# A change to a kernel

A Trainium2 kernel in raw Bass. Each change is traced through the code before it is run; then its result is given, and at the end why.

## The inputs

From the reference program:

~~~python
kernel_name = 'mk_adj_resnorm_d2_adj_r2_0a8c50'
~~~

The reference program's inputs, by name, type and shape:

~~~text
x: float32 [8, 1024, 512]
adj: float32 [8, 1024, 1024]
L0_gnn_mean_relation: float32 [4]
L0_gnn_precision_relation: float32 [4]
L0_gnn_W: float32 [4, 128, 512]
L1_gnn_router_w: float32 [512, 4]
L1_gnn_router_b: float32 [4]
L1_gnn_expert_w: float32 [4, 512, 512]
L1_gnn_bn_gamma: float32 [4, 512]
L1_gnn_bn_beta: float32 [4, 512]
~~~

## The kernel

This version passes the check below. Parts that the changes do not touch are left out, as marked.

~~~python
from contextlib import ExitStack
import concourse.bass as bass
from concourse import mybir
ALU = mybir.AluOpType
ACT = mybir.ActivationFunctionType
F32 = mybir.dt.float32
F16 = mybir.dt.float16
I32 = mybir.dt.int32
AX_X = mybir.AxisListType.X
P = 128
LN_EPS = 1e-5
BN_EPS = 1e-5
SUM_SCALE = 2.0 ** 60
X_SCALE = 2.0 ** 4
W0_SCALE = 2.0 ** 8
ADJ_SCALE = 2.0 ** 10
X1_SCALE = 2.0 ** 8
OUT_EPS = LN_EPS * X1_SCALE ** 2
Z_SCALE = 2.0
W_SCALE = 2.0 ** 8
SOLO = 2
OTHERS = (0, 1, 3)
COLUMN = {0: 0, 1: 1, 3: 2, 2: 3}
ADJ_RING = 3
X_RING = 10
RING = 6
Z_LAG = 9
O_LAG = 13
def wait(eng, sem, value):
    if value > 0:
        eng.wait_ge(sem, value)
def gnn_program(nc, x, adj, mean_rel, prec_rel, w0, router_w, router_b, expert_w, gamma, beta, x1_spill,
                out_spill, w_planes, out):
    NB, NR, D = x.shape
    NK = mean_rel.shape[0]
    E = expert_w.shape[0]
    T = NR // P
    C = D // P
    G = 4
    HALF = NR // 2
    TILES = NB * T
    KW = D // NK
    LAST = TILES + O_LAG + 2
    KEPT = TILES - O_LAG - 1
    assert KEPT == TILES - 2 * T + 2
    assert T == 8 and C == 4 and NK == 4 and HALF == 512 and KW == P and E == 4
    with ExitStack() as ctx:
        def sb(name, shape, dt=F32):
            return ctx.enter_context(nc.sbuf_tensor(name, shape, dt))
        def sem(name):
            return ctx.enter_context(nc.semaphore(name))
        def sems(name, n):
            return [sem(f"{name}{i}") for i in range(n)]
        adj_in = sb("adj_in", [P, ADJ_RING, NR])
        x_in = sb("x_in", [P, X_RING, D])
        adjT = sb("adjT", [P, 2, 2, T, NR], F16)
        x1p = sb("x1p", [P, 2, 2, T, D], F16)
        w_sel = sb("w_sel", [P, 2, C, D], F16)
        w0T = sb("w0T", [P, 2, C, D], F16)
        x_turn = sb("x_turn", [P, 2, 2, 2, C, P], F16)
        adj_cut = sb("adj_cut", [P, 2, 2, NR], F16)
        wgt = sb("wgt", [P, 2, NK - 1, NR])
        zT = sb("zT", [P, 2, 2, C, HALF], F16)
        o_stage = sb("o_stage", [P, 2, HALF])
        ident = sb("ident", [P, P])
        ones = sb("ones", [1, P])
        ones_h = sb("ones_h", [P, 2], F16)
        neg_mu = sb("neg_mu", [P, NK])
        two_var = sb("two_var", [P, NK])
        root = sb("root", [P, NK])
        spread_of = sb("spread_of", [P, NK])
        eps = sb("eps", [P, 3])
        minus_half = sb("minus_half", [P, T])
# ... lines 74 to 103 left out
        ps_t = ctx.enter_context(nc.psum_tensor("ps_t", [P, 2, 512], F32))
        ps_z = ctx.enter_context(nc.psum_tensor("ps_z", [P, 2, 512], F32))
        ps_h = ctx.enter_context(nc.psum_tensor("ps_h", [P, 2, 512], F32))
        ps_o = ctx.enter_context(nc.psum_tensor("ps_o", [P, 512], F32))
        ps_s = ctx.enter_context(nc.psum_tensor("ps_s", [P, 512], F32))
# ... lines 109 to 115 left out
        gauss_landed, router_landed, bn_landed = sem("gauss_landed"), sem("router_landed"), sem("bn_landed")
        pe_h, pe_z, pe_o = (sem(f"pe_{k}") for k in ("h", "z", "o"))
        pe_mean, pe_score, pe_w0, pe_hot, pe_back = (sem(f"pe_{k}") for k in ("mean", "score", "w0", "hot", "back"))
        act_sq, act_w, act_solo = (sem(f"act_{k}") for k in ("sq", "w", "solo"))
# ... lines 120 to 126 left out
            sem(f"dve_{k}") for k in ("tot", "ws", "rest", "y", "stat", "mv"))
        dve_z, dve_ostat, dve_omv, dve_sumT = (sem(f"dve_{k}") for k in ("z", "ostat", "omv", "sumT"))
        dve_routing, dve_route = sem("dve_routing"), sem("dve_route")
        pool_alpha, pool_gauss = sem("pool_alpha"), sem("pool_gauss")
        dve_w0, dve_wlo, dve_bn = sem("dve_w0"), sem("dve_wlo"), sem("dve_bn")
        dve_y2, dve_stat2, dve_mv2 = (sem(f"dve_{k}") for k in ("y2", "stat2", "mv2"))
        act_whi, pool_const, pool_nmr = sem("act_whi"), sem("pool_const"), sem("pool_nmr")
        pool_half, pool_var, pool_rstd = sem("pool_half"), sem("pool_var"), sem("pool_rstd")
        pool_as, pool_ah, pool_al = (sem(f"pool_{k}") for k in ("as", "ah", "al"))
        pool_xs, pool_xh, pool_xl = (sem(f"pool_{k}") for k in ("xs", "xh", "xl"))
        pool_neg, pool_x1, pool_1h, pool_1l = (sem(f"pool_{k}") for k in ("neg", "x1", "1h", "1l"))
        o_back, x1_back, y_stored = (sems(name, RING) for name in ("o_back", "x1_back", "y_stored"))
        xT, x_cut = x_turn[:, 0], x_turn[:, 1]
        def flat(tensor, names):
            return tensor.rearrange(f"p {names} -> p ({names})")
        PART = T * D // 2
        wgt_flat = flat(wgt[:], "a k n")
        adjT_flat = flat(adjT[:], "a h t n").bitcast(F32)
        x1p_flat = flat(x1p[:], "a h t n").bitcast(F32)
        zT_flat = flat(zT[:], "a h c n").bitcast(F32)
        def part(whole, i, at=0):
            return whole[:, at + i * PART:at + (i + 1) * PART]
        def parts(whole, i):
            return [part(whole, i), part(whole, i + 1)]
        r_mv = adj_in[:, 2, 0:8 * T].rearrange("p (i t s) -> p i t s", i=4, s=2)
        r_neg, r_std, r_nmr, r_lnv = (adj_in[:, 2, k * 4 * T:(k + 1) * 4 * T].rearrange("p (i t) -> p i t", i=4) for k in (2, 3, 4, 5))
        FIRST_KEPT = (TILES - T) % X_RING
        assert FIRST_KEPT + G == X_RING
        o_areas = [parts(wgt_flat, 1),
                   [part(wgt_flat, 0), flat(adj_cut[:], "a h n").bitcast(F32)],
                   [flat(x_turn[:], "s a h c n").bitcast(F32), flat(w0T[:], "a c n").bitcast(F32)],
                   parts(adjT_flat, 2),
                   parts(adjT_flat, 4),
                   [part(x1p_flat, 3), flat(w_sel[:], "a c n").bitcast(F32)]]
        y_areas = [None,
                   parts(adjT_flat, 0),
                   parts(x1p_flat, 0),
                   [part(flat(adj_in[:], "a n"), 0), part(x1p_flat, 2)],
                   parts(adjT_flat, 6),
                   parts(zT_flat, 0)]
        o_buf = [[h.rearrange("p (a c n) -> p a c n", a=2, c=C // 2) for h in o] for o in o_areas]
        y_buf = [[x_in[:, FIRST_KEPT:X_RING, :], x_in[:, 0:G, :]]] + [
            [h.rearrange("p (t n) -> p t n", t=G) for h in y] for y in y_areas[1:] + o_areas[2:4]]
        bn_a = o_stage[:, 1, 0:2 * NB * C * E]
        def o_chunk(i, k):
            return o_buf[i][k // 2][:, :, k % 2, :]
        def o_part(i, k, half, columns=slice(0, HALF)):
            return o_buf[i][k // 2][:, half, k % 2, columns]
        def o_rows(n, k, t):
            half, at = t // G, t % G
            return o_part(n % RING, k, half, slice(at * P, (at + 1) * P) if n == 0 else slice(at, HALF, G))
        def rows_of(x, n):
            return x.rearrange("b (g t p) n -> b g p t n" if n == 0 else "b (g p t) n -> b g p t n", g=2, p=P)[batch_of(n)]
        o_lines = out_spill.rearrange("b w r -> b (w r)").rearrange("b (h p a c n) -> b h p a c n", h=2, p=P, a=2, c=C // 2)
        def y_row(i, t):
            return y_buf[i][t // G][:, t % G, :]
        early_in = flat(adjT[:, 1], "h t n").bitcast(F32).rearrange("p (e n) -> p e n", e=E)
        late_in = flat(w_sel[:], "a c n").bitcast(F32)
        plane_buf = [flat(x1p[:, 1], "h t n").rearrange("p (e a n) -> p e a n", e=2, a=2),
                     flat(zT[:], "a h c n").rearrange("p (e a n) -> p e a n", e=2, a=2)]
        def planes(e):
            return plane_buf[e // 2][:, e % 2]
        def expert_in(e):
            return early_in[:, e, :] if e < E - 1 else late_in
        def expert_half(i):
            return i // 2, slice(i % 2 * C * D // 2, (i % 2 + 1) * C * D // 2)
        w0_banks = [ps_z[:, 0, :], ps_z[:, 1, :], ps_o[:], ps_s[:]]
        w0_in = wgt_flat[:, 3 * NR:3 * NR + NK * D].rearrange("p (k d) -> p k d", k=NK)
        ps_y = [ps_t[:, 0, :], ps_t[:, 1, :], ps_h[:, 0, :], ps_h[:, 1, :]]
        def batch_of(n):
            return NB - 1 - n if n < 2 else n - 2
        def landed(sems_, n):
            return sems_[n % RING], n // RING * 32 + (32 if n % RING else 0)
        END_ROWS = NB * T - G
        def even_rows(j):
            return (j + 1) // 2 if j <= END_ROWS else END_ROWS // 2 + j - END_ROWS
        def is_even(j):
            return j % 2 == 0 or j >= END_ROWS
        BY_POOL = (2, 5)
        DVE_COLS, ACT_COLS = slice(0, 2 * P), slice(2 * P, HALF)
        def affine_done(n):
            if n in BY_POOL:
                return pool_affine, C * (BY_POOL.index(n) + 2)
            return act_affine, C * (n + 1 - sum(m < n for m in BY_POOL))
        def landed_o(n):
            return o_back[n % RING], 32 if n < RING else 64 + (32 if n % RING else 0)
        def std_group(n, half):
            return n + 1 + (half if n == 0 else 1) + (half if n == NB - 1 else 0)
        def second_bank(u):
            return u > KEPT + 2 and u % 2 == 1
        FLUSH = TILES - T + Z_LAG
        def z_unit(n):
            if n <= Z_LAG + 2:
                return ((), (0,), (1, 2))[n - Z_LAG] if n >= Z_LAG else ()
            return range(n - Z_LAG, min(TILES, n - Z_LAG + 1))
        def o_units(n):
            u = n - O_LAG
            if n == FLUSH:
                return range(u, TILES - T)
            if FLUSH < n < TILES - T + O_LAG:
                return range(0)
            return range(max(0, u), min(TILES, u + 1))
        def z_ahead_of_o(n):
            return z_taken_first(n) or (n - O_LAG) % T == 0
        def z_taken_first(n):
            return n in (FLUSH - 1, TILES - 1 + Z_LAG)
        def ps_out(u):
            return ps_t[:, 0, :] if second_bank(u) else ps_o[:]
        def out_unit(u):
            half, k = u % T // G, u % G
            if u >= KEPT:
                return o_part(0 if u // T == NB - 1 else 1, k, half)
            return o_stage[:, k % 2, :]
        BN_VAR, BN_DONE, BN_ALL = 16, 21, 23
        block = ctx.enter_context(nc.Block())
        @block.sync
        def _(sp):
# ... lines 244 to 246 left out
            def load_adj(m):
                wait(sp, act_solo, m - ADJ_RING + 1)
                sp.dma_start(adj_in[:, m % ADJ_RING, :], adj_tiles[m]).then_inc(adj_landed[m % ADJ_RING], 16)
            def load_x(m):
                if m >= X_RING:
                    pair = (m - X_RING) // 2
                    sp.wait_ge(x1_stored[pair % 5], 16 * (pair // 5 + 1))
                    sp.wait_ge(pool_1l, m - X_RING + 1)
                sp.dma_start(x_in[:, m % X_RING, :], x_tiles[m]).then_inc(x_landed[m % X_RING], 16)
            def turn_adj(m):
                b, t = m // T, m % T
                if m == T:
                    sp.wait_ge(dve_wlo, 2 * (E - 1))
                if t == 0:
                    wait(sp, pe_z, (b - 2) * T + G)
                if t == G:
                    wait(sp, pe_z, (b - 2) * T + T)
                sp.wait_ge(pool_al, m + 1)
                sp.dma_start_transpose(adjT[:, b % 2, :, :, t * P:(t + 1) * P].rearrange("p h t n -> p (h t) n"),
                                       flat(adj_cut[:, m % 2], "h n")).then_inc(adj_turned[m % 2], 16)
            def turn_x(m):
                wait(sp, pe_h, m - 1)
                sp.wait_ge(pool_xl, m + 1)
                sp.dma_start_transpose(xT[:, m % 2].rearrange("p h c n -> p (h c) n"),
                                       flat(x_cut[:, m % 2], "h c n")).then_inc(x_turned[m % 2], 16)
            def load_expert(e):
                sp.dma_start(expert_in(e).rearrange("p (c k) -> p c k", c=C),
                             expert_w.rearrange("e (c p) k -> e p c k", p=P)[e]).then_inc(experts_landed[e], 16)
            def fetch_o(n):
                i, b = n % RING, batch_of(n)
                if n == 1:
                    sp.wait_ge(dve_ws, NK * (TILES - 1))
                    for k in range(2):
                        sp.wait_ge(o_stored[k], KEPT // 2 * 16)
                        sp.dma_start(o_part(i, k, 0), o_lines[b, 0, :, 0, k, :]).then_inc(o_back[i], 16)
                elif 1 < n < NB:
                    if n == 2:
                        sp.wait_ge(pe_h, TILES)
                    elif n == 3:
                        sp.wait_ge(pe_z, TILES - T)
                    elif n == 4:
                        sp.wait_ge(pe_z, TILES)
                    elif n == 5:
                        sp.wait_ge(pe_o, TILES)
                    for k in range(2):
                        sp.wait_ge(o_stored[k], (b + 1) * T * 8)
                    if n >= RING:
                        for half in range(2):
                            sp.wait_ge(pe_back, (n - RING) * T + (half + 1) * G)
                            for h in range(2):
                                sp.dma_start(o_buf[i][h][:, half], o_lines[b, h, :, half]).then_inc(o_back[i], 16)
                        return
                    for h in range(2):
                        sp.dma_start(o_buf[i][h], o_lines[b, h]).then_inc(o_back[i], 16)
            def store_y(n):
                for g in range(2):
                    dst = rows_of(out, n)[g]
                    if n == NB - 1 and g == 1:
                        sp.wait_ge(dve_out, G // 2)
                        sp.dma_start(dst[:, 0:G // 2], y_buf[n][g][:, 0:G // 2]).then_inc(y_stored[n % RING], 16)
                        sp.wait_ge(act_out, G + G // 2)
                        sp.dma_start(dst[:, G // 2:G], y_buf[n][g][:, G // 2:G]).then_inc(y_stored[n % RING], 16)
                        continue
                    if n == NB - 2 and g == 1:
                        sp.wait_ge(act_out, G)
                    else:
                        sp.wait_ge(pool_out, n * T + (g + 1) * G - (G if n == NB - 1 else 0))
                    sp.dma_start(dst, y_buf[n][g]).then_inc(y_stored[n % RING], 16)
            def fetch_x1(n):
                i, b = n % RING, batch_of(n)
                if n >= RING:
                    sp.wait_ge(pe_back, (n - RING + 3) * T)
                elif n == 5:
                    sp.wait_ge(pe_o, TILES)
                elif n == 3:
                    sp.wait_ge(act_solo, TILES)
                elif n in (1, 2):
                    sp.wait_ge(pe_z, TILES - T)
                for pair in range(b * G, (b + 1) * G):
                    sp.wait_ge(x1_stored[pair % 5], 16 * (pair // 5 + 1))
                for g in range(2):
                    if n == 3 and g == 1:
                        sp.wait_ge(pe_z, TILES)
                    src = rows_of(x1_spill, n)[g]
                    sp.dma_start(y_buf[n][g], src).then_inc(x1_back[i], 16)
            sp.dma_start(two_var[:], prec_rel.rearrange("(o k) -> o k", o=1).broadcast_to([P, NK])).then_inc(gauss_landed, 16)
            load_adj(0)
            load_x(0)
            sp.dma_start(w0_in, w0.rearrange("n o d -> o n d")).then_inc(w0_landed, 16)
            load_adj(1)
            load_x(1)
            load_x(2)
            load_expert(0)
            turn_adj(0)
            turn_x(0)
            sp.dma_start(rw[:], router_w.rearrange("(c p) e -> p c e", p=P)).then_inc(router_landed, 16)
            sp.dma_start(rb[:], router_b.rearrange("(o e) -> o e", o=1)).then_inc(router_landed, 16)
            turn_x(1)
            for n in range(LAST):
                b, u = n // T, n - O_LAG
                if n % 2 == 0 and 0 <= n - 4 < TILES - T:
                    pair = (n - 4) // 2
                    sp.wait_ge(pool_x1, 2 * pair + 2)
                    at = 2 * pair % X_RING
                    sp.dma_start(x1_pairs[pair], x_in[:, at:at + 2, :]).then_inc(x1_stored[pair % 5], 16)
                if n + 2 < TILES:
                    load_adj(n + 2)
                if n + 3 < TILES:
                    load_x(n + 3)
                if u % T == 0 and 0 <= u < TILES:
                    m = u // T
                    if m == NB - 1:
                        for i in range(1, 3):
                            fetch_o(i)
                            fetch_x1(i)
                        fetch_o(3)
                    sp.wait_ge(dve_route, m + 1)
                    wait(sp, pe_o, u)
                    if u == 0:
                        sp.wait_ge(planes_stored, 16 * E)
                    e = sp.value_load(sc_int[0:1, m % 2:m % 2 + 1], min_val=0, max_val=E - 1)
                    sp.dma_start(w_sel[:], w_planes[e]).then_inc(w_landed, 16)
                if n in (3, 5, 7, 9):
                    e = (n - 3) // 2
                    sp.wait_ge(dve_wlo, 2 * e + 2)
                    sp.dma_start(w_planes[e].rearrange("p a c k -> p a (c k)"), planes(e)).then_inc(planes_stored, 16)
                if n + 1 < TILES:
                    turn_adj(n + 1)
                if 0 <= u - 1 < KEPT:
                    half, k = (u - 1) % T // G, (u - 1) % G
                    sp.wait_ge(act_o, u)
                    dst = o_lines[(u - 1) // T, k // 2, :, half, k % 2, :]
                    sp.dma_start(dst, o_stage[:, k % 2, :]).then_inc(o_stored[k % 2], 16)
                if n + 2 < TILES:
                    turn_x(n + 2)
                if n in (0, 2, 4):
                    load_expert(n // 2 + 1)
                if n == 7:
                    with nc.allow_non_contiguous_dma("two small transposed tables"):
                        for k in range(C):
                            sp.dma_start(gamT[:, :, k], gamma[:, k * P:(k + 1) * P].rearrange("e p -> p e")).then_inc(bn_landed, 16)
                            sp.dma_start(betT[:, :, k], beta[:, k * P:(k + 1) * P].rearrange("e p -> p e")).then_inc(bn_landed, 16)
            fetch_x1(3)
            for n in range(4, RING):
                fetch_o(n)
                fetch_x1(n)
            fetch_o(6)
            store_y(0)
            fetch_o(7)
            store_y(1)
            fetch_x1(6)
            store_y(2)
            fetch_x1(7)
            for n in range(3, NB):
                store_y(n)
            for i in range(RING):
                sp.wait_ge(y_stored[i], len(range(i, NB, RING)) * 32 + (16 if i == (NB - 1) % RING else 0))
        @block.gpsimd
        def _(pool):
            g = nc.gpsimd
            def cut_adj(m):
                tile, cut = adj_in[:, m % ADJ_RING, :], adj_cut[:, m % 2]
                pool.wait_ge(adj_landed[m % ADJ_RING], 16 * (m // ADJ_RING + 1))
                if m == 0:
                    pool.wait_ge(dve_as, 1)
                else:
                    g.tensor_scalar(tile, tile, ADJ_SCALE, 1.0, ALU.mult, ALU.mult).then_inc(pool_as, 1)
                    pool.wait_ge(pool_as, m)
                wait(pool, adj_turned[m % 2], 16 * (m // 2))
                g.tensor_scalar(cut[:, 0, :], tile, 1.0, 1.0, ALU.mult, ALU.mult).then_inc(pool_ah, 1)
                pool.wait_ge(pool_ah, m + 1)
                g.tensor_tensor(cut[:, 1, :], tile, cut[:, 0, :], ALU.subtract).then_inc(pool_al, 1)
            def cut_x(m):
                tile, cut = x_in[:, m % X_RING, :], x_cut[:, m % 2].rearrange("p h c n -> p h (c n)")
                pool.wait_ge(x_landed[m % X_RING], 16 * (m // X_RING + 1))
                g.tensor_scalar(tile, tile, X_SCALE, 1.0, ALU.mult, ALU.mult).then_inc(pool_xs, 1)
                pool.wait_ge(pool_xs, m + 1)
                wait(pool, x_turned[m % 2], 16 * (m // 2))
                g.tensor_scalar(cut[:, 0, :], tile, 1.0, 1.0, ALU.mult, ALU.mult).then_inc(pool_xh, 1)
                pool.wait_ge(pool_xh, m + 1)
                g.tensor_tensor(cut[:, 1, :], tile, cut[:, 0, :], ALU.subtract).then_inc(pool_xl, 1)
            def norm_pair(p):
# ... lines 429 to 437 left out
                for m in (2 * p, 2 * p + 1):
# ... lines 439 to 443 left out
                    if t == 0:
                        wait(pool, pe_z, (b - 1) * T)
                        if b == 1:
                            pool.wait_ge(planes_stored, 16 * E)
# ... lines 448 to 470 left out
            for n in range(TILES + 4):
                if n + 1 < TILES:
                    cut_adj(n + 1)
                if n + 2 < TILES:
                    cut_x(n + 2)
                if n % 2 == 1 and 0 <= n - 3 < TILES:
                    norm_pair((n - 3) // 2)
            smalls = [0]
            def minus_mean(n, first, last):
                at, even, odd = n % 4, slice(first, last, 2), slice(first + 1, last, 2)
                pool.wait_ge(dve_mv2, even_rows(n * T + last))
                g.tensor_scalar(r_neg[:, at, even], r_mv[:, at, even, 0], -1.0, 1.0, ALU.mult, ALU.mult).then_inc(pool_small, 1)
                pool.wait_ge(dve_y2, n * T + last)
                g.tensor_scalar(r_neg[:, at, odd], r_mv[:, at, odd, 0], -1.0 / D, 1.0, ALU.mult, ALU.mult).then_inc(pool_small, 1)
                smalls[0] += 2
                pool.wait_ge(pool_small, smalls[0])
            def minus_mean_over_std(n, first, last):
                at, rows = n % 4, slice(first, last)
                g.tensor_tensor(r_nmr[:, at, rows], r_neg[:, at, rows], r_std[:, at, rows], ALU.mult).then_inc(pool_nmr, 1)
            def norm_rows(n, rows):
                for t in rows:
                    row = y_row(n, t)
                    g.tensor_scalar(row, row, r_neg[:, n % 4, t:t + 1], r_std[:, n % 4, t:t + 1],
                                    ALU.add, ALU.mult).then_inc(pool_out, 1)
            def affine(n):
                i, b = n % RING, batch_of(n)
                for k in range(C):
                    block = o_part(i, k, 1) if n == 0 else o_chunk(i, k)
                    g.tensor_scalar(block, block, b_sb[:, b, k:k + 1],
                                    b_sb[:, b, C + k:C + k + 1], ALU.mult, ALU.add).then_inc(pool_affine, 1)
# ... lines 501 to 525 left out
        def _(act):
# ... lines 527 to 530 left out
            def load_spread(k):
                act.reg_load(spread[k], spread_of[0:1, k:k + 1].bitcast(I32))
            def square(n, k, to):
                s.activation(to, adj_in[:, n % ADJ_RING, :], ACT.Square, bias=neg_mu[:, k:k + 1],
                             scale=spread[k]).then_inc(act_sq, 1)
            def weigh_others(n):
                act.wait_ge(act_sq, NK * n + NK - 1)
                w = flat(wgt[:, n % 2], "k n")
                s.activation(w, w, ACT.Exp, scale=-1.0).then_inc(act_w, 1)
            def weigh_solo(n):
                act.wait_ge(act_sq, NK * n + NK)
                wait(act, dve_ws, NK * n - 1)
                s.activation(tot, adj_in[:, n % ADJ_RING, :], ACT.Exp, scale=-1.0).then_inc(act_solo, 1)
            def sum_reciprocal(m):
                act.wait_ge(dve_tot, 3 * m + 3)
                s.activation(tot, tot, ACT.Ln, scale=SUM_SCALE).then_inc(act_ln, 1)
                act.wait_ge(act_ln, m + 1)
                s.activation(tot, tot, ACT.Exp, scale=-1.0).then_inc(act_rec, 1)
            def take_z(n):
                for u in z_unit(n):
                    half, k = u % T // G, u % G
                    act.wait_ge(pe_z, u + 1)
                    if k == 0:
                        wait(act, pe_o, u - G)
                    if u == 0:
                        act.wait_ge(planes_stored, 16 * E)
                    s.activation(zT[:, 0, half, k, :], ps_z[:, u % 2, :], ACT.Copy,
                                 scale=Z_SCALE / (ADJ_SCALE * X1_SCALE)).then_inc(act_z, 1)
            def take_o(n):
                for u in o_units(n):
                    k = u % G
                    act.wait_ge(pe_o, u + 1)
                    if u >= KEPT:
                        act.wait_ge(dve_ws, NK * (TILES if u // T == NB - 1 else TILES - 1))
                        for j in range(2):
                            act.wait_ge(adj_turned[j], 16 * TILES // 2)
                    else:
                        wait(act, o_stored[k % 2], u // 2 * 16)
                        wait(act, dve_ostat, u - 1)
                    if u == TILES - 1:
                        act.wait_ge(dve_ostat, TILES)
                    s.activation(out_unit(u), ps_out(u), ACT.Copy).then_inc(act_o, 1)
            for n in range(LAST):
                if n < TILES:
                    wait(act, pool_as, n)
                    wait(act, dve_ws, NK * (n - 1))
                    if n == 1:
                        act.wait_ge(pe_w0, C)
                    if n == 0:
                        act.wait_ge(dve_as, 1)
                        act.wait_ge(pool_gauss, 2)
                    for j, k in enumerate(OTHERS):
                        if n == 0:
                            load_spread(k)
                        square(n, k, wgt[:, n % 2, j, :])
                if 1 <= n <= 2 * E:
                    e, part_ = expert_half(n - 1)
                    act.wait_ge(experts_landed[e], 16)
                    s.activation(planes(e)[:, 0, part_], expert_in(e)[:, part_], ACT.Copy, scale=W_SCALE).then_inc(act_whi, 1)
                if z_taken_first(n - 1):
                    take_z(n - 1)
                take_o(n - 1)
                if not z_taken_first(n - 1):
                    take_z(n - 1)
                if 0 <= n - 1 < TILES:
                    sum_reciprocal(n - 1)
                if n < TILES:
                    weigh_others(n)
                    act.wait_ge(pool_al, n + 1)
                    if n == 0:
                        load_spread(SOLO)
                    square(n, SOLO, adj_in[:, n % ADJ_RING, :])
                    weigh_solo(n)
                if n == 0:
                    for c in range(C):
                        act.wait_ge(pe_w0, c + 1)
                        s.activation(w0T[:, 0, c, :], w0_banks[c], ACT.Copy, scale=W0_SCALE).then_inc(act_w0, 1)
            act.wait_ge(dve_bn, BN_VAR)
            s.activation(e_lnv[:], e_sq[:], ACT.Ln, bias=eps_bn).then_inc(act_bn, 1)
            act.wait_ge(act_bn, 1)
            s.activation(e_sb[:, :, 0:C], e_lnv[:], ACT.Exp, scale=-0.5).then_inc(act_bn, 1)
            act.wait_ge(dve_bn, BN_DONE)
            def affine(n, chunks):
                i, b = n % RING, batch_of(n)
                if n == 1:
                    act.wait_ge(dve_bn, BN_ALL)
                if n < 2:
                    act.wait_ge(act_o, TILES)
                if n > 0:
                    act.wait_ge(*landed_o(n))
                for k in chunks:
                    block = o_part(i, k, 0, ACT_COLS) if n == 0 else o_chunk(i, k)
                    s.activation(block, block, ACT.Identity,
                                 bias=b_sb[:, b, C + k:C + k + 1], scale=b_sb[:, b, k:k + 1]).then_inc(act_affine, 1)
            def odd_squares(n, h):
                for t in (h * G + 1, h * G + 3):
                    k = n * G + t // 2
                    act.wait_ge(dve_y2, n * T + t + 1)
                    wait(act, act_ssq, k - 1)
                    s.activation(ps_z[:, k % 2, :], y_row(n, t), ACT.Square, bias=r_mv[:, n % 4, t, 0:1],
                                 scale=-float(D), accum_out=r_mv[:, n % 4, t, 1:2]).then_inc(act_ssq, 1)
            def norm(n, rows):
                for t in rows:
                    row = y_row(n, t)
                    s.activation(row, row, ACT.Identity, bias=r_nmr[:, n % 4, t:t + 1],
                                 scale=r_std[:, n % 4, t:t + 1]).then_inc(act_out, 1)
            lns = [0]
            def inverse_std(n, first, last):
                at = n % 4
                groups = [(slice(first, last), 1.0)]
                if n * T + last <= END_ROWS:
                    groups = [(slice(first, last, 2), 1.0), (slice(first + 1, last, 2), float(D) ** -3)]
                    act.wait_ge(act_ssq, n * G + last // 2)
                act.wait_ge(dve_mv2, even_rows(n * T + last))
                for rows, scale in groups:
                    s.activation(r_lnv[:, at, rows], r_mv[:, at, rows, 1], ACT.Ln, bias=eps_out, scale=scale).then_inc(act_lnv, 1)
                lns[0] += len(groups)
                act.wait_ge(act_lnv, lns[0])
                s.activation(r_std[:, at, first:last], r_lnv[:, at, first:last], ACT.Exp, scale=-0.5).then_inc(act_std, 1)
# ... lines 650 to 653 left out
            for n in range(2, NB + 1):
                ahead = n + 1 < NB and n + 1 not in BY_POOL
                if ahead:
                    affine(n + 1, (0, 1))
# ... lines 658 to 670 left out
        def _(dve):
# ... lines 672 to 678 left out
            def split_w0():
                for c in range(C):
                    dve.wait_ge(act_w0, c + 1)
                    v.scalar_tensor_tensor(out=w0T[:, 1, c, :], in0=w0_banks[c], scalar=W0_SCALE, in1=w0T[:, 0, c, :],
                                           op0=ALU.mult, op1=ALU.subtract).then_inc(dve_w0, 1)
                dve.wait_ge(router_landed, 32)
                dve.wait_ge(pool_const, 3)
                v.tensor_scalar(iota_f[:], iota_i[:], 1.0 / E, None, ALU.mult).then_inc(dve_w0, 1)
                dve.wait_ge(dve_w0, C)
                v.tensor_scalar(sc_place, iota_i[:], 1.0 / E, None, ALU.mult).then_inc(dve_w0, 1)
            done = [0]
            def then(ins):
                done[0] += 1
                ins.then_inc(dve_bn, 1)
                dve.wait_ge(dve_bn, done[0])
            def expert_shares():
                dve.wait_ge(pe_hot, 1)
                then(v.tensor_copy(hot[:], ps_s[:, 64:64 + NB * E].rearrange("p (b e) -> p b e", b=NB)))
                then(v.tensor_reduce(e_cnt[:], hot[:].rearrange("p b e -> p e b"), AX_X, ALU.add))
                then(v.tensor_scalar(e_cnt[:], e_cnt[:], 1.0 / NR, None, ALU.max))
                then(v.reciprocal(e_cnt[:], e_cnt[:]))
                for b in range(NB):
                    last = v.tensor_tensor(hot_part[:, b, :], hot[:, b, :], e_cnt[:], ALU.mult)
                then(last)
                dve.wait_ge(bn_landed, 16 * 2 * C)
                v.tensor_scalar(betT[:], betT[:], X1_SCALE, None, ALU.mult)
                then(v.tensor_scalar(gamT[:], gamT[:], X1_SCALE, None, ALU.mult))
# ... lines 706 to 720 left out
            def route(n, k):
# ... lines 722 to 724 left out
                if k == 0:
                    dve.wait_ge(pe_score, b + 1)
                    step = v.scalar_tensor_tensor(out=sc, in0=ps_s[0:1, 8:8 + E], scalar=1.0 / (NR * X1_SCALE),
                                                  in1=rb[:], op0=ALU.mult, op1=ALU.add)
                else:
# ... lines 730 to 743 left out
            def low_z(u):
                dve.wait_ge(act_z, u + 1)
                half, k = u % T // G, u % G
                v.scalar_tensor_tensor(out=zT[:, 1, half, k, :], in0=ps_z[:, u % 2, :],
                                       scalar=Z_SCALE / (ADJ_SCALE * X1_SCALE), in1=zT[:, 0, half, k, :],
                                       op0=ALU.mult, op1=ALU.subtract).then_inc(dve_z, 1)
            def y_stats(m):
                dve.wait_ge(dve_y, m + 1)
                v.bn_stats(y_stat[:, m % 2, :], x_in[:, m % X_RING, :]).then_inc(dve_stat, 1)
            def y_mean_var(m):
                dve.wait_ge(dve_stat, m + 1)
                wait(dve, pool_x1, m // 2 * 2 - 2)
                v.memset(pad, 0.0)
                v.bn_aggr(y_mv[:, m // 2 % 2, m % 2, :], y_stat[:, m % 2, :]).then_inc(dve_mv, 1)
            def o_stats(u):
                b, half, k = u // T, u % T // G, u % G
                if u == TILES - 1:
                    dve.wait_ge(pe_o, u + 1)
                else:
                    dve.wait_ge(act_o, u + 1)
                v.bn_stats(o_stat[:, b % 2, k, half, :], ps_out(u) if u == TILES - 1 else out_unit(u)).then_inc(dve_ostat, 1)
                chunks = range(C) if k == 3 else ()
                if b == NB - 1:
                    chunks = (k,)
                if half == 1 and chunks:
                    dve.wait_ge(dve_ostat, u + 1)
                    v.memset(pad, 0.0)
# ... lines 771 to 774 left out
            def row_sums(m):
# ... lines 776 to 783 left out
                dve.wait_ge(dve_rest, m + 1)
                v.tensor_scalar(wsum[:, m % 2, NK - 1:NK], rest[:], -1.0, NR / W0_SCALE,
                                ALU.mult, ALU.add).then_inc(dve_ws, 1)
                route(m + 1, 3)
# ... lines 788 to 799 left out
                                                  in1=row[:, f], op0=ALU.mult, op1=ALU.add)
                    if k == 1:
                        route(m + 1, 4)
                if kernels[-1] == NK - 1:
                    last.then_inc(dve_y, 1)
            def sum_of_two(n, j):
                if n not in range(TILES):
                    return
                if j == 0:
                    dve.wait_ge(act_w, n + 1)
                    dve.wait_ge(act_solo, n + 1)
                wait(dve, dve_tot, 3 * n + j if j else 0)
                v.tensor_tensor(tot, tot, wgt[:, n % 2, j, :], ALU.add).then_inc(dve_tot, 1)
            for n in range(LAST):
                if 0 <= n - 2 < TILES:
                    y_stats(n - 2)
                if n != FLUSH:
                    for u in z_unit(n - 1):
                        low_z(u)
                if 0 <= n - 2 < TILES:
                    y_mean_var(n - 2)
                for u in o_units(n - 1):
                    o_stats(u)
                if 1 <= n <= 2 * E:
                    e, part_ = expert_half(n - 1)
                    dve.wait_ge(act_whi, n)
                    v.scalar_tensor_tensor(out=planes(e)[:, 1, part_], in0=expert_in(e)[:, part_], scalar=W_SCALE,
                                           in1=planes(e)[:, 0, part_], op0=ALU.mult, op1=ALU.subtract).then_inc(dve_wlo, 1)
                if n % T == 3 and 0 < n // T <= NB:
                    b = n // T - 1
                    dve.wait_ge(pe_mean, b + 1)
                    v.tensor_copy(sumT[:], ps_s[:, 0:C]).then_inc(dve_sumT, 1)
                    dve.wait_ge(dve_sumT, 2 * b + 1)
                    v.tensor_tensor(sumT[:], sumT[:], ps_s[:, C:2 * C], ALU.add).then_inc(dve_sumT, 1)
                if 0 <= n - 1 < TILES:
                    row_sums(n - 1)
                    if n == FLUSH - 1:
                        for u in z_unit(n):
                            low_z(u)
                else:
# ... lines 840 to 856 left out
            then(v.tensor_tensor(newest[:, :, 1], newest[:, :, 1], bn_a[:, 0:C], ALU.add))
            then(v.tensor_tensor(e_sum[:], flat(newest, "c s").rearrange("p (o k) -> p o k", o=1).broadcast_to([P, E, 2 * C]),
                                 hot_part[:, NB - 1, :].rearrange("p (e o) -> p e o", o=1).broadcast_to([P, E, 2 * C]),
                                 ALU.mult))
# ... lines 861 to 871 left out
            def batch_shares(first, last):
                count = last - first
                prod = bn_a[:, 0:count * 2 * C * E].rearrange("p (b k e) -> p b k e", k=2 * C, e=E)
                of_expert = e_sb[:].rearrange("p e k -> p k e").rearrange("p (o k) e -> p o k e", o=1)
                of_batch = hot[:, first:last, :].rearrange("p b (o e) -> p b o e", o=1)
                then(v.tensor_tensor(prod, of_expert.broadcast_to([P, count, 2 * C, E]),
                                     of_batch.broadcast_to([P, count, 2 * C, E]), ALU.mult))
                then(v.tensor_reduce(b_sb[:, first:last, :], prod, AX_X, ALU.add))
# ... lines 880 to 888 left out
            def tail_stats(j):
                d = even_rows(j)
                dve.wait_ge(dve_y2, j + 1)
                wait(dve, dve_mv2, d - 1)
                v.bn_stats(y_stat[:, d % 2, :], y_row(j // T, j % T)).then_inc(dve_stat2, 1)
            def tail_mean_var(j):
                d = even_rows(j)
                dve.wait_ge(dve_stat2, d + 1)
                if j == NB * T - 1:
                    dve.wait_ge(dve_mv2, d)
                v.memset(pad, 0.0)
                v.bn_aggr(r_mv[:, j // T % 4, j % T, :], y_stat[:, d % 2, :]).then_inc(dve_mv2, 1)
            dve.wait_ge(pool_1l, TILES)
            dve.wait_ge(dve_mv, TILES)
            for j in range(NB * T + 2):
                if j < NB * T:
                    n, t = j // T, j % T
                    if t == 0:
                        wait(dve, *landed(x1_back, n))
                    row = y_row(n, t)
                    if t == 0:
                        wait(dve, pool_out, (n - 3) * T)
                    dve.wait_ge(pe_back, j + 1)
                    if is_even(j):
                        v.scalar_tensor_tensor(out=row, in0=ps_y[t % 4], scalar=0.0, in1=row, op0=ALU.max,
                                               op1=ALU.add).then_inc(dve_y2, 1)
                    else:
                        v.scalar_tensor_tensor(out=row, in0=ps_y[t % 4], scalar=0.0, in1=row, op0=ALU.max, op1=ALU.add,
                                               accum_out=r_mv[:, n % 4, t, 0:1]).then_inc(dve_y2, 1)
                if 0 <= j - 1 < NB * T and is_even(j - 1):
                    tail_stats(j - 1)
                if 0 <= j - 2 and is_even(j - 2):
                    tail_mean_var(j - 2)
            late = slice(G + G // 2, T)
# ... lines 923 to 929 left out
        def _(pe):
            te = nc.tensor
            PRODUCTS = ((0, 0), (0, 1), (1, 0))
# ... lines 933 to 938 left out
            pe.wait_ge(dve_w0, C + 2)
            def mean(b, half):
                for c in range(C):
                    for t in range(half * G, (half + 1) * G):
                        for side in range(2):
                            at = half * C + c
                            last = te.matmul(ps_s[:, at:at + 1], x1p[:, b % 2, side, t, c * P:(c + 1) * P], ones_h[:, 0:1],
                                             start=(t % G + side == 0), stop=(t % G == G - 1 and side == 1))
                return last
            def h_product(n):
                pe.wait_ge(x_turned[n % 2], 16 * (n // 2 + 1))
                wait(pe, dve_y, n - 1)
                for c in range(C):
                    for i, (left, right) in enumerate(PRODUCTS):
                        last = te.matmul(ps_h[:, n % 2, :], xT[:, n % 2, left, c, :], w0T[:, right, c, :],
                                         start=(c + i == 0), stop=(c == C - 1 and i == 2))
                last.then_inc(pe_h, 1)
            def z_product(u):
                b, half, k = u // T, u % T // G, u % G
                if k == 0:
                    for j in range(2):
                        pe.wait_ge(adj_turned[j], 16 * (u + G) // 2)
                wait(pe, dve_z, u - 1)
                for t in range(T):
                    if u % T == 0:
                        pe.wait_ge(pool_1l, u + t + 1)
                    for i, (left, right) in enumerate(PRODUCTS):
                        last = te.matmul(ps_z[:, u % 2, :], x1p[:, b % 2, left, t, k * P:(k + 1) * P],
                                         adjT[:, b % 2, right, t, half * HALF:(half + 1) * HALF],
                                         start=(t + i == 0), stop=(t == T - 1 and i == 2))
                last.then_inc(pe_z, 1)
                if u % T == 0:
                    mean(b, 1).then_inc(pe_mean, 1)
            def o_product(u):
                half, k = u % T // G, u % G
                if u % T == 0:
                    pe.wait_ge(w_landed, 16 * (u // T + 1))
                if k == 0:
                    pe.wait_ge(dve_z, u + G)
                if second_bank(u):
                    pe.wait_ge(dve_ws, NK * TILES)
                wait(pe, act_o, u - 1 if u > KEPT + 2 else u)
                for c in range(C):
                    for i, (left, right) in enumerate(PRODUCTS):
                        last = te.matmul(ps_out(u), w_sel[:, left, c, k * P:(k + 1) * P], zT[:, right, half, c, :],
                                         start=(c + i == 0), stop=(c == C - 1 and i == 2))
                last.then_inc(pe_o, 1)
            for n in range(LAST):
                if n % T == 4 and 0 < n // T <= NB:
                    b = n // T - 1
                    pe.wait_ge(dve_sumT, 2 * b + 2)
# ... lines 990 to 999 left out
                if z_ahead_of_o(n):
                    for u in z_unit(n):
                        z_product(u)
                for u in o_units(n):
                    o_product(u)
                if not z_ahead_of_o(n):
                    for u in z_unit(n):
                        z_product(u)
                if n % T == 6 and 0 <= n - 6 < TILES:
                    b = n // T
                    pe.wait_ge(pool_1l, b * T + G)
                    wait(pe, dve_route, b)
                    mean(b, 0)
            for n in range(NB):
                for t in range(T):
                    if n == 0 and t == 0:
                        pe.wait_ge(dve_affine, C)
                    if n == 0 and t == 2:
                        pe.wait_ge(act_affine, C)
                    if n == 0 and t == G:
                        pe.wait_ge(pool_affine, C)
                    if n > 0 and t == 0:
                        pe.wait_ge(*affine_done(n))
                    wait(pe, dve_y2, n * T + t - 3)
                    for c in range(C):
                        last = te.transpose(ps_y[t % 4][:, c * P:(c + 1) * P], o_rows(n, c, t),
                                            ident[:])
                    last.then_inc(pe_back, 1)
_INS = ['x', 'adj', 'L0_gnn_mean_relation', 'L0_gnn_precision_relation', 'L0_gnn_W', 'L1_gnn_router_w',
        'L1_gnn_router_b', 'L1_gnn_expert_w', 'L1_gnn_bn_gamma', 'L1_gnn_bn_beta']
def kernel(**inputs):
# ... lines 1031 to 1036 left out
    for name in _INS:
        a = _np.ascontiguousarray(inputs[name])
        arrays[f"in_{name}_dram"] = a
        args.append(nc.dram_tensor(f"in_{name}_dram", a.shape, _mybir.dt.from_np(a.dtype), kind="ExternalInput").ap())
    nb, rows, width = inputs['x'].shape
    x1_spill = nc.dram_tensor("x1_spill", (nb, rows, width), F32, kind="Internal").ap()
    out_spill = nc.dram_tensor("out_spill", (nb, width, rows), F32, kind="Internal").ap()
    out = nc.dram_tensor("out_0_dram", (nb, rows, width), F32, kind="ExternalOutput").ap()
    experts, _, wide = inputs['L1_gnn_expert_w'].shape
    w_planes = nc.dram_tensor("w_planes", (experts, 128, 2, width // 128, wide), _mybir.dt.float16, kind="Internal").ap()
# ... lines 1047 to 1050 left out
~~~

## The check

Each version is built for the chip and then run in the instruction-level simulator with its race detector on. The run must end, and the outputs must be finite and agree with the reference within bounds. A version can fail by a data race, a semaphore race, a deadlock, NaN or inf, wrong values, a read of memory that it has not written, or a refusal by the build. The simulator fills memory that was never written with NaN and refuses most reads of bytes that still belong to an earlier tile. The race detector takes semaphore waits and drains, with what follows from them, as order. Queue order serves between TensorE's matmuls and transposes, except in the row-tile case below; on another engine it does not order a compute instruction's write after an earlier compute instruction's read, whatever the distance. It also counts as data races, when nothing orders them, two engines on one PSUM bank and 32-partition quadrant, reads included; two matmuls from different row tiles of one tiling mode into one bank and quadrant; and two Pool instructions in which different Q7 cores both read or both write the same 16 partitions, the cores being counted from each operand's start partition. A wait on an engine's compute instruction covers its earlier compute instructions. Most reads of SBUF or PSUM bytes last written under another tensor's name are refused, padding included.

## Change 1, to the kernel above

~~~diff
--- before.py
+++ after.py
@@ -53,7 +53,7 @@
             return [sem(f"{name}{i}") for i in range(n)]
         adj_in = sb("adj_in", [P, ADJ_RING, NR])
         x_in = sb("x_in", [P, X_RING, D])
-        adjT = sb("adjT", [P, 2, 2, T, NR], F16)
+        adjT = sb("adjT", [P, 2, 2, 2, T, HALF], F16)
         x1p = sb("x1p", [P, 2, 2, T, D], F16)
         w_sel = sb("w_sel", [P, 2, C, D], F16)
         w0T = sb("w0T", [P, 2, C, D], F16)
@@ -141,7 +141,7 @@
             return tensor.rearrange(f"p {names} -> p ({names})")
         PART = T * D // 2
         wgt_flat = flat(wgt[:], "a k n")
-        adjT_flat = flat(adjT[:], "a h t n").bitcast(F32)
+        adjT_flat = flat(adjT[:], "a g h t n").bitcast(F32)
         x1p_flat = flat(x1p[:], "a h t n").bitcast(F32)
         zT_flat = flat(zT[:], "a h c n").bitcast(F32)
         def part(whole, i, at=0):
@@ -180,7 +180,7 @@
         o_lines = out_spill.rearrange("b w r -> b (w r)").rearrange("b (h p a c n) -> b h p a c n", h=2, p=P, a=2, c=C // 2)
         def y_row(i, t):
             return y_buf[i][t // G][:, t % G, :]
-        early_in = flat(adjT[:, 1], "h t n").bitcast(F32).rearrange("p (e n) -> p e n", e=E)
+        early_in = flat(adjT[:, 1], "g h t n").bitcast(F32).rearrange("p (e n) -> p e n", e=E)
         late_in = flat(w_sel[:], "a c n").bitcast(F32)
         plane_buf = [flat(x1p[:, 1], "h t n").rearrange("p (e a n) -> p e a n", e=2, a=2),
                      flat(zT[:], "a h c n").rearrange("p (e a n) -> p e a n", e=2, a=2)]
@@ -219,6 +219,8 @@
             if n <= Z_LAG + 2:
                 return ((), (0,), (1, 2))[n - Z_LAG] if n >= Z_LAG else ()
             return range(n - Z_LAG, min(TILES, n - Z_LAG + 1))
+        def z_halves(n):
+            return z_unit(n)[:1], z_unit(n)[1:]
         def o_units(n):
             u = n - O_LAG
             if n == FLUSH:
@@ -262,7 +264,7 @@
                 if t == G:
                     wait(sp, pe_z, (b - 2) * T + T)
                 sp.wait_ge(pool_al, m + 1)
-                sp.dma_start_transpose(adjT[:, b % 2, :, :, t * P:(t + 1) * P].rearrange("p h t n -> p (h t) n"),
+                sp.dma_start_transpose(adjT[:, b % 2, t // G, :, :, t % G * P:(t % G + 1) * P].rearrange("p h t n -> p (h t) n"),
                                        flat(adj_cut[:, m % 2], "h n")).then_inc(adj_turned[m % 2], 16)
             def turn_x(m):
                 wait(sp, pe_h, m - 1)
@@ -285,7 +287,7 @@
                     elif n == 3:
                         sp.wait_ge(pe_z, TILES - T)
                     elif n == 4:
-                        sp.wait_ge(pe_z, TILES)
+                        sp.wait_ge(pe_z, TILES - G)
                     elif n == 5:
                         sp.wait_ge(pe_o, TILES)
                     for k in range(2):
@@ -326,6 +328,7 @@
                     sp.wait_ge(x1_stored[pair % 5], 16 * (pair // 5 + 1))
                 for g in range(2):
                     if n == 3 and g == 1:
+                        fetch_o(4)
                         sp.wait_ge(pe_z, TILES)
                     src = rows_of(x1_spill, n)[g]
                     sp.dma_start(y_buf[n][g], src).then_inc(x1_back[i], 16)
@@ -353,16 +356,16 @@
                     load_adj(n + 2)
                 if n + 3 < TILES:
                     load_x(n + 3)
-                if u % T == 0 and 0 <= u < TILES:
-                    m = u // T
+                if (u + 1) % T == 0 and 0 <= u + 1 < TILES:
+                    m = (u + 1) // T
                     if m == NB - 1:
                         for i in range(1, 3):
                             fetch_o(i)
                             fetch_x1(i)
                         fetch_o(3)
                     sp.wait_ge(dve_route, m + 1)
-                    wait(sp, pe_o, u)
-                    if u == 0:
+                    wait(sp, pe_o, u + 1)
+                    if m == 0:
                         sp.wait_ge(planes_stored, 16 * E)
                     e = sp.value_load(sc_int[0:1, m % 2:m % 2 + 1], min_val=0, max_val=E - 1)
                     sp.dma_start(w_sel[:], w_planes[e]).then_inc(w_landed, 16)
@@ -387,9 +390,9 @@
                             sp.dma_start(gamT[:, :, k], gamma[:, k * P:(k + 1) * P].rearrange("e p -> p e")).then_inc(bn_landed, 16)
                             sp.dma_start(betT[:, :, k], beta[:, k * P:(k + 1) * P].rearrange("e p -> p e")).then_inc(bn_landed, 16)
             fetch_x1(3)
-            for n in range(4, RING):
-                fetch_o(n)
-                fetch_x1(n)
+            fetch_x1(4)
+            fetch_o(5)
+            fetch_x1(5)
             fetch_o(6)
             store_y(0)
             fetch_o(7)
@@ -546,8 +549,8 @@
                 s.activation(tot, tot, ACT.Ln, scale=SUM_SCALE).then_inc(act_ln, 1)
                 act.wait_ge(act_ln, m + 1)
                 s.activation(tot, tot, ACT.Exp, scale=-1.0).then_inc(act_rec, 1)
-            def take_z(n):
-                for u in z_unit(n):
+            def take_z(units):
+                for u in units:
                     half, k = u % T // G, u % G
                     act.wait_ge(pe_z, u + 1)
                     if k == 0:
@@ -588,14 +591,15 @@
                     act.wait_ge(experts_landed[e], 16)
                     s.activation(planes(e)[:, 0, part_], expert_in(e)[:, part_], ACT.Copy, scale=W_SCALE).then_inc(act_whi, 1)
                 if z_taken_first(n - 1):
-                    take_z(n - 1)
+                    take_z(z_halves(n - 1)[0])
                 take_o(n - 1)
                 if not z_taken_first(n - 1):
-                    take_z(n - 1)
+                    take_z(z_halves(n - 1)[0])
                 if 0 <= n - 1 < TILES:
                     sum_reciprocal(n - 1)
                 if n < TILES:
                     weigh_others(n)
+                    take_z(z_halves(n - 1)[1])
                     act.wait_ge(pool_al, n + 1)
                     if n == 0:
                         load_spread(SOLO)
@@ -814,7 +818,7 @@
                 if 0 <= n - 2 < TILES:
                     y_stats(n - 2)
                 if n != FLUSH:
-                    for u in z_unit(n - 1):
+                    for u in (*z_halves(n - 2)[1], *z_halves(n - 1)[0]):
                         low_z(u)
                 if 0 <= n - 2 < TILES:
                     y_mean_var(n - 2)
@@ -964,7 +968,7 @@
                         pe.wait_ge(pool_1l, u + t + 1)
                     for i, (left, right) in enumerate(PRODUCTS):
                         last = te.matmul(ps_z[:, u % 2, :], x1p[:, b % 2, left, t, k * P:(k + 1) * P],
-                                         adjT[:, b % 2, right, t, half * HALF:(half + 1) * HALF],
+                                         adjT[:, b % 2, half, right, t, :],
                                          start=(t + i == 0), stop=(t == T - 1 and i == 2))
                 last.then_inc(pe_z, 1)
                 if u % T == 0:
~~~

### Trace

1. Hunks, in order.
 - `adjT` changes from `[P,2,2,T,NR]` to `[P,2,2,2,T,HALF]`, indexed (batch parity, half, plane, t, row).
 - `adjT_flat` and `early_in` flatten the new axes.
 - `z_halves(n)` splits `z_unit(n)` into its first unit and the rest.
 - `turn_adj` writes into `t // G` at column `t % G * P`.
 - `fetch_o(4)` waits for `pe_z` TILES - G, and is now called inside `fetch_x1(3)` before `g == 1`. The tail calls become `fetch_x1(4)`, `fetch_o(5)`, `fetch_x1(5)`.
 - The `w_sel` load moves one SP trip earlier (`u + 1`).
 - ACT `take_z` receives units; the second half moves behind `weigh_others`. DVE `low_z` takes the second half one trip later.
 - `z_product` reads `adjT[:, b % 2, half, right, t, :]`.

2. Sizes. `FIRST_KEPT + G == X_RING` requires (NB-1)*8 mod 10 = 6, and the code's `fetch_o(7)`/`fetch_x1(7)` fit NB = 8. So TILES = 64, KEPT = 50, FLUSH = 65. `adjT` per partition: 2*2*2*8*512 = 32768 fp16 before and after, so space is unchanged.

3. Does the transposed tile still land where the matmul reads? The source is `flat(adj_cut[:, m % 2], "h n")`, 2048 columns, or 16 blocks of 128. The destination `p h t n -> p (h t) n` has plane step 8*512 = 4096 and t step 512, so (h t) merges evenly. For m = 5: half 1, columns 128:256. `z_product` with half 1 reads all 512 columns for each (right, t), matching old columns 512:1024. Offsets are multiples of 256 B, satisfying the 32-byte alignment the Trainium skill's DMA page asks of a transpose. Values agree.

4. Are the reuse waits of `turn_adj` enough? At t = 0 it waits for `pe_z` (b-2)*T+G and writes only half 0; at t = G for (b-2)*T+T and writes half 1. For m = 16 that is `pe_z` 4, units 0..3, all readers of half 0 of batch 0. For m = 8 the wait on `dve_wlo` 6 covers `early_in`, whose experts 0..2 occupy 6144 of 8192 floats in `adjT[:, 1]`; `dve_wlo` itself follows `act_whi`. Closed by those two waits.

5. Which bytes do the parts now name? PART is 2048 floats, 8 KiB; one (half, plane) slab is 8*512*2 = 8 KiB. Parts 0,1 are parity 0 half 0; 2,3 parity 0 half 1; 4,5 parity 1 half 0; 6,7 parity 1 half 1.
 `o_areas[3]` (2,3) and `y_areas[1]` (0,1) are gated at `pe_z` 56, after batch 6, the last even batch. `o_areas[4]` is 4,5 and `y_areas[4]` is 6,7, both batch 7.

6. Is `pe_z` 60 enough for `fetch_o(4)`? Units 56..59 are half 0 of batch 7 and read only parts 4,5. Units 60..63 read 6,7. The transposes writing 4,5 (m = 56..59) were awaited by PE at u = 56: `16 * (u + G) // 2` = 480 per semaphore, 30 each, exactly m 0..59. So `pe_z` 60 orders both earlier reads and writes, and the in-flight transposes of m = 60..63 target other bytes. The DRAM side waits for `o_stored` (2+1)*64 = 192, 12 stores per parity, which is batches 0..2. `o_back[4]` still gets 32, which `landed_o(4)` expects. ACT's in-place affine on that buffer touches only 4,5.

7. Did `fetch_x1(4)` lose a wait? It has no wait of its own on `pe_z`. It follows `fetch_x1(3)` on SP, which runs `sp.wait_ge(pe_z, TILES)` before its g = 1 load. Parts 6,7 are free then. `fetch_o(5)` uses x1p part 3 and `w_sel`, and waits for `pe_o` TILES after the same `pe_z` wait. The nested `fetch_o(4)` has its own local `i` and `b`, so `x1_back[i]` remains index 3.

8. The `w_sel` load, first trip: n = 12, u = -1, m = 0. `wait(sp, pe_o, 0)` is nothing; `planes_stored` 64 covers the readers of `late_in`, since each plane store waited for `dve_wlo`. Can SP block on `dve_route` 1 before issuing `turn_adj(13)` and `turn_x(14)` that route needs? The score is formed at PE trip 12 after `dve_sumT` from DVE trip 11. PE 12 uses x tile 12, turned at SP trip 10, and unit 3, which needs only adj 0..3. ACT 12 needs `pool_al` 13, whose `adj_turned` count is 96, up to m = 10. None needs turn 13 of adj or 14 of x. Part of `route` is left out; even if it spilled into DVE trip 13, `cut_adj(13)` needs turn 11 and x tile 13 was turned at SP 11.

9. Middle trip: n = 20, m = 1, `pe_o` 8. `o_product(7)` is PE trip 20. It needs `act_o` 7, take of unit 6 at ACT trip 20, which needs `o_stored[0]` 48: units 0, 2, 4, the last issued at SP trip 18. x tile 20 was turned at SP 18. No edge leads back to the tail of SP trip 20. The overwrite of `w_sel` follows all eight products, and `o_product(8)` waits for `w_landed` 32.

10. Last trip: n = 68, m = 7. `pe_o` 56 comes from PE trip 65 (`o_units(65)` = 52..55). The fetches before it need `dve_ws` 252, `o_stored` 400 (25 stores each, the last at SP trip 63), `pe_h` 64, `pe_z` 56 and x1 pairs stored by SP 58. All lie earlier. `dve_route` 8 needs the score of PE trip 68, which needs `dve_sumT` of DVE trip 67; SP has no turns left to withhold. No cycle.

11. The z split: only n = 11 gives two units, (1) and (2). `z_halves` on other trips gives an empty second part; slices work on tuples and ranges.
 ACT trip 12 takes 1, then `sum_reciprocal(11)`, `weigh_others(12)`, then 2. DVE trip 12 does `low_z(1)`; trip 13 does 2 then 3. Order of `act_z` and `dve_z` is still 1,2,3.
 Could ACT stall? Taking unit 2 waits for `pe_z` 3; `z_product(2)` at PE 11 waits for `dve_z` 1, done at DVE 11. Could PE stall? `z_product(3)` waits for `dve_z` 2 (DVE 12), `z_product(4)` for 3 (DVE 13), `o_product(0)` for 4 (DVE 13). None feeds DVE 12.

12. PSUM banks: `ps_z` bank 0 holds unit 2 until `dve_z` 3; `z_product(4)` waits for exactly that, and `low_z(2)` waits for `act_z` 3, so ACT and DVE never read the bank together. Bank 1 with units 1 and 3 is gated by `dve_z` 2. The later take does not open a collision.

13. Weighing: no fault follows from the printed lines. The riskiest new access is the early DMA of `fetch_o(4)` over `adjT` while batch 7's second half is still multiplied; the half-major layout with `sp.wait_ge(pe_z, TILES - G)` closes it. The remaining doubt is the omitted part of `route`. The forecast is a pass.

Verdict before the run: it passes the check (chance of passing: 88 in 100).

### Result

The version passed the check.

## Why change 1 passed

A near version failed with a data race:

~~~text
RaceCondition: Single-core race (core 0)
WRITE(adjT) without proper synchronization with prior op WRITE(adjT) that updates o_back4 to 16, but this WRITE only waited on o_back4 >= 0. Both are SDMA packets (numbered per (queue, engine) ring, over the whole run, in the order their producers registered them): prior is packets on HWDGE queue of SP (qSPDynamicHW) engines 0,1,2,3,4,5,6,7,8,9,10,11,12,13,14,15 (#373 on engine 0); current is packets on HWDGE queue of SP (qSPDynamicHW) engines 0,1,2,3,4,5,6,7,8,9,10,11,12,13,14,15 (#376 on engine 0): same ring (engine 0), but no packet from #373 up to (not including) #376 carries DMB or WB, an [cut]
[cut]
~~~

From that version to this one:

~~~diff
--- before.py
+++ after.py
@@ -391,7 +391,7 @@
                             sp.dma_start(betT[:, :, k], beta[:, k * P:(k + 1) * P].rearrange("e p -> p e")).then_inc(bn_landed, 16)
             fetch_x1(3)
-            for n in range(4, RING):
-                fetch_o(n)
-                fetch_x1(n)
+            fetch_x1(4)
+            fetch_o(5)
+            fetch_x1(5)
             fetch_o(6)
             store_y(0)
~~~

The delicate move is the fetch into `o_buf[4]`, parts 4 and 5 of `adjT_flat`. `fetch_o(4)` now runs inside `fetch_x1(3)`, just before `sp.wait_ge(pe_z, TILES)`. It may run once only, and the tail secures that: the loop `for n in range(4, RING):`, its only caller in the kernel before the change, gives way to `fetch_x1(4)`, `fetch_o(5)`, `fetch_x1(5)`.

The near version kept the loop, so `fetch_o(4)` ran twice. Its second call met only `pe_z` 60 and `o_stored` 192, both already satisfied; neither waits for the first call's data. Hence the message: a second WRITE(adjT) beside one that "updates o_back4 to 16", having waited only for `o_back4 >= 0`. The message gives the deciding rule: same ring, with no barrier packet between. The Trainium skill's DMA page agrees that DMAs on one ring are unordered without a completion wait. Two calls would also have raised `o_back[4]` to 64 while `landed_o(4)` asks for 32, so ACT's in-place affine could start before the second copy, which could then put back untransformed data (not run).

The earlier start itself is held by `sp.wait_ge(pe_z, TILES - G)`: units 56 to 59 are the last readers of those parts.

The trace in hindsight. The forecast was right. Step 6 decided it: `pe_z` 60 frees parts 4 and 5, and "`o_back[4]` still gets 32", which holds only because `fetch_o(4)` runs once. Step 1 listed the new tail calls and step 7 checked what `fetch_x1(4)` and `fetch_o(5)` wait for, but no step asked whether the old loop's call would have duplicated the nested one; the near version failed exactly there. Steps 8 to 10 lean on `route` and on the left-out PE lines for where the score is formed. The pass settles, for the simulator, the doubt kept in step 13 about a deadlock through the earlier `w_sel` load; it settles nothing about the chip.

To carry over. When a DMA fetch is moved into another helper, check that its old call site is gone: a second issue writes the same buffer with no wait on the first one's semaphore and breaks the count its consumer waits for.
